# A change to a kernel

A Trainium2 kernel in raw Bass. Each change is traced through the code before it is run; then its result is given, and at the end why.

## The inputs

From the reference program:

~~~python
kernel_name = 'mk_seq_postln_d2_jaxref_r8_107ed4'
~~~

The reference program's inputs, by name, type and shape:

~~~text
L0_attn_x: float32 [16, 256, 128]
L0_attn_W_qkv: float32 [128, 384]
L0_attn_b_qkv: float32 [384]
L0_attn_W_proj: float32 [128, 128]
L0_attn_b_proj: float32 [128]
L0_ffn_q_nw: float32 [255, 128]
L0_ffn_q_nb: float32 [255]
L0_ffn_q_w1: float32 [256, 128, 16]
L0_ffn_q_b1: float32 [256, 16]
L0_ffn_q_w2: float32 [256, 16, 128]
L0_ffn_q_b2: float32 [256, 128]
L0_ffn_k_nw: float32 [255, 128]
L0_ffn_k_nb: float32 [255]
L0_ffn_k_w1: float32 [256, 128, 16]
L0_ffn_k_b1: float32 [256, 16]
L0_ffn_k_w2: float32 [256, 16, 128]
L0_ffn_k_b2: float32 [256, 128]
L0_ffn_v_nw: float32 [255, 128]
L0_ffn_v_nb: float32 [255]
L0_ffn_v_w1: float32 [256, 128, 16]
L0_ffn_v_b1: float32 [256, 16]
L0_ffn_v_w2: float32 [256, 16, 128]
L0_ffn_v_b2: float32 [256, 128]
L0_ffn_f_nw: float32 [255, 128]
L0_ffn_f_nb: float32 [255]
L0_ffn_f_w1: float32 [256, 128, 16]
L0_ffn_f_b1: float32 [256, 16]
L0_ffn_f_w2: float32 [256, 16, 128]
L0_ffn_f_b2: float32 [256, 128]
L1_attn_Wg: float32 [128, 128]
L1_attn_bg: float32 [128]
L1_attn_Wv: float32 [128, 128]
L1_attn_bv: float32 [128]
L1_attn_Wd: float32 [128, 128]
L1_attn_bd: float32 [128]
L1_ffn_Wqkv: float32 [6, 128, 3072]
L1_ffn_q_scale: float32 [6, 64]
L1_ffn_k_scale: float32 [6, 64]
L1_ffn_Wo: float32 [6, 1024, 128]
L1_ffn_ln_g: float32 [6, 128]
L1_ffn_ln_b: float32 [6, 128]
L1_ffn_W1: float32 [6, 128, 682]
L1_ffn_b1: float32 [6, 682]
L1_ffn_W2: float32 [6, 341, 128]
L1_ffn_b2: float32 [6, 128]
~~~

## The kernel

This version passes the check below. Parts that the changes do not touch are left out, as marked.

~~~python
from contextlib import ExitStack
import numpy as np
import concourse.bass as bass
from concourse import mybir
F32 = mybir.dt.float32
BF16 = mybir.dt.bfloat16
F32R = mybir.dt.float32r
U32 = mybir.dt.uint32
I32 = mybir.dt.int32
ALU = mybir.AluOpType
ACT = mybir.ActivationFunctionType
AX_X = mybir.AxisListType.X
# ... lines 13 to 33 left out
def causal_attention(nc, dram, X, rows_dram):
    with ExitStack() as ctx:
        def sb(name, shape, dt=F32):
            return ctx.enter_context(nc.sbuf_tensor("a_" + name, shape, dt))
# ... lines 38 to 72 left out
        banks = [ctx.enter_context(nc.psum_tensor(f"a_bank{i}", [128, 512], F32)) for i in range(8)]
        names = """w_in memset_done bias_done xf_ready qk_done first_ready rest_ready second_ready split_ready v_done v_ready
# ... lines 75 to 78 left out
        def wait(eng, name, seq, per=1, part=None):
            if isinstance(seq, int) and not 0 <= seq < SEQS:
# ... lines 81 to 85 left out
        def live(seq):
            return not isinstance(seq, int) or 0 <= seq < SEQS
# ... lines 88 to 100 left out
        def _(sp):
            for dst, name in ((Wqk, "A_Wqk"), (Wv, "A_Wv"), (Wp, "A_Wp"), (qk_bias, "A_qk_bias"), (later, "A_later"),
                              (p_bias, "A_p_bias"), (neg_ident, "neg_ident")):
                sp.dma_start(dst[:], dram[name]).then_inc(s["w_in"], 16)
            sp.dma_start(v_bias[:], dram["A_v_bias"].partition_broadcast(128)).then_inc(s["w_in"], 16)
            for dst, name in ((ident_b, "ident_b"), (mask_q, "mask_q"), (mask_k, "mask_k")):
                sp.dma_start(dst[:], dram[name]).then_inc(s["w_in"], 16)
# ... lines 108 to 113 left out
        def _(pe):
            pe.wait_ge(s["w_in"], 16 * n_loads)
# ... lines 116 to 138 left out
            def score_bank(bank, mask, left, right, rows, i, j, left_late, right_late, par, done):
# ... lines 140 to 143 left out
                at = slice(64 * (i % 2), 64 * (i % 2) + rows)
                for n, g in enumerate(gs):
                    mm = nc.tensor.matmul(bank[:, width * n:width * n + width], left[at, par, 2 * g + i // 2, left_late],
                                          right[at, par, 2 * g + i // 2, right_late], start=False, stop=n == len(gs) - 1,
                                          skip_group_check=True)
                mm.then_inc(s[done], 1)
            def scores(k, par, job):
# ... lines 151 to 161 left out
                if j == 0:
                    score_bank(banks[job % 4], mask_q[:, 128:256], qs, ks, A_ROWS, i, j, slice(0, 128), slice(0, 128), par, "s_done")
                else:
                    score_bank(banks[job % 4], mask_q[:], qs, ks, A_ROWS, i, j, slice(128, 256), slice(0, 256), par, "s_done")
            def scores_turned(p, was, job):
# ... lines 167 to 175 left out
                if j == 0:
                    score_bank(banks[job % 4], mask_k[:, 0:128], ks, qs, A_AUG, i, j, slice(128, 256), slice(128, 256), was, "st_done")
                else:
                    score_bank(banks[job % 4], mask_k[:], ks, qs, A_AUG, i, j, slice(0, 128), slice(0, 256), was, "st_done")
            def attend(t, par, quarter):
                if not live(t):
                    return
                gp, what, g = quarter // 4, quarter // 2 % 2, quarter % 2
# ... lines 184 to 191 left out
                bank, at, G = banks[6 + what], 256 * g, 2 * gp + g
                for tile in range(2):
                    for i in range(4):
                        w = ones[:] if what else V[:, par, tile, 4 * G + i, :]
                        rhs = PTa[:, par, i, G, :] if tile == 0 else PTb[:, par, i, G, :]
                        mm = nc.tensor.matmul(bank[32 * i:32 * i + 32, at + 128 * tile:at + 256], w, rhs,
# ... lines 198 to 249 left out
        def _(act):
            act.wait_ge(s["bias_done"], 1)
            act.wait_ge(s["memset_done"], 5)
            def first_piece(k, job):
# ... lines 254 to 257 left out
                for g in range(2):
                    G = 2 * (job % 4) + g
# ... lines 260 to 304 left out
        def _(pool):
# ... lines 306 to 326 left out
            def slot(k, par):
                if live(k):
                    wait(pool, "qk_done", k - 2, 8)
                    wait(pool, "v_done", k - 2)
                    pool.sem_inc(s["gate"], 1)
# ... lines 332 to 337 left out
        def _(dve):
            dve.wait_ge(s["w_in"], 16 * n_loads)
# ... lines 340 to 342 left out
            def rest_of(k, job):
# ... lines 344 to 350 left out
                for g in range(2):
                    G = 2 * (job % 4) + g
                    cols = slice(256 * g, 256 * g + 256)
# ... lines 354 to 378 left out
            def pieces_of_maxima(k):
# ... lines 380 to 386 left out
                nc.vector.tensor_tensor(mx_rest[:, 0], mx[:], piece(0), ALU.subtract).then_inc(s["piece_ready"], 1)
# ... lines 388 to 390 left out
                nc.vector.tensor_tensor(mx_rest[:, 1], mx_rest[:, 0], piece(1), ALU.subtract).then_inc(s["piece_ready"], 1)
# ... lines 392 to 422 left out
            def centred(t):
# ... lines 424 to 427 left out
                nc.vector.tensor_tensor(xc[:], r[:], banks[7][:, 0:T], ALU.subtract).then_inc(s["xc_ready"], 1)
# ... lines 429 to 498 left out
CHUNKS = 32
CHUNK_LEAVES = LEAVES // CHUNKS
SLOTS = 64
SG = 4
# ... lines 503 to 507 left out
SRING = 2
# ... lines 509 to 515 left out
def standardise(nc, dram, X, XN):
    with ExitStack() as ctx:
        def sb(name, shape, dt=F32):
            return ctx.enter_context(nc.sbuf_tensor("n_" + name, shape, dt))
# ... lines 520 to 571 left out
        def _(dve):
            def centre(b):
# ... lines 574 to 576 left out
                nc.vector.tensor_tensor(xc[:, b % 4, :].rearrange("p (s t) -> p s t", t=T), X[:, BATCH * b:BATCH * b + BATCH, PAD:],
                                        ps[:, b % 2, :].rearrange("p (s t) -> p s t", t=T), ALU.subtract).then_inc(s["xc_ready"], 1)
# ... lines 579 to 590 left out
def routed_feed_forwards(nc, dram, src, modules, act_func, rows_dram, out_dram, scattered, gathered, bias_dram, table, pos):
    with ExitStack() as ctx:
        n_mod = len(modules)
        tag = modules[0][0]
        def sb(name, shape, dt=F32):
            return ctx.enter_context(nc.sbuf_tensor(f"{tag}_{name}", shape, dt))
# ... lines 597 to 631 left out
        pos_i = sb("pos_i", [128, NT], U32)
        pos_row = sb("pos_row", [128, NT], U32)
        pos_slot = sb("pos_slot", [128, NT], U32)
# ... lines 635 to 654 left out
        py = ctx.enter_context(nc.psum_tensor(f"{tag}_ps_y", [128, 512], F32))
        names = """consts_in nodes_in memset_done rows_done rows_ready node_ready bits_done bits_ready match_done onehot_ready
            oc_done oc_ready cnt_done before_ready place_ready count_ready row_ready small restart_set tiles_ready chunk_ready pos_ready mod_ready
            in0 in1 w_in0 w_in1 w_in2 bias_in bias_split bias_out b_in mask_in w1_ready b_ready xt_done xt_ready oh_ready hid_done hm_ready
            out_done y_ready y_out0 y_out1 gate_pool""".split()
# ... lines 660 to 665 left out
        def leaf_rows(m):
            first = CHUNK_LEAVES * PIECES
            return slice(32 * m, 32 * m + first), slice(32 * m + first, 32 * m + 32)
# ... lines 669 to 678 left out
        def live(q):
            return not isinstance(q, int) or 0 <= q < n_steps
# ... lines 681 to 683 left out
        def _(sp):
# ... lines 685 to 693 left out
            def load_weights(m):
                name, _, half = modules[m]
                quarter = CHUNKS // 4
                for part in range(4):
                    at = CHUNKS * half + quarter * part
                    sp.dma_start(table[:, at:at + quarter, :], dram[name + "_w"][:, quarter * part:quarter * part + quarter, :])\
                        .then_inc(s[f"w_in{m}"], 16)
# ... lines 701 to 735 left out
        def _(pe):
            pe.wait_ge(s["consts_in"], 16 * len(consts))
            pe.wait_ge(s["memset_done"], 5)
            def build_rows(k):
                if k >= 2:
                    pe.wait_ge(s["rows_ready"], k - 1)
                for t in range(4):
                    at = 512 * k + 128 * t
                    mm = nc.tensor.transpose(ph[:, k % 2, 128 * t:128 * t + 128], src[:, at:at + 128], ident[:])
# ... lines 745 to 778 left out
            def turn(q, u):
                r, at = u // 2 % SRING, SG * (u % 2)
                quad = q // UNROLL if isinstance(q, int) else (q - u) // UNROLL
                pe.wait_ge(s[f"in{r}"], 16 * quad + 16)
                if not isinstance(q, int) or q >= 1:
                    pe.wait_ge(s["xt_ready"], q)
                    pe.wait_ge(s["oh_ready"], q)
                for j in range(SG):
                    nc.tensor.transpose(px[:, 128 * j:128 * j + 128], xrow[:, r, at + j, 0:D], ident[:])
                for j in range(SG):
                    mm = nc.tensor.matmul(pl[0:BROWS, 128 * j:128 * j + 128], xrow[:, r, at + j, D:ROW].bitcast(BF16), ident_b[:],
                                          start=True, stop=True)
                mm.then_inc(s["xt_done"], 1)
            def hidden(q, u):
# ... lines 793 to 796 left out
                if not isinstance(q, int) or q >= 2:
                    pe.wait_ge(s["hm_ready"], q - 1)
                for j in range(SG):
                    cols = slice(128 * j, 128 * j + 128)
                    nc.tensor.matmul(ph[:, u % 2, cols], W1[:, u % 2, j, :], xT[:, u % 2, cols], start=j == 0, stop=False,
                                     skip_group_check=True)
                for j in range(SG):
                    cols = slice(128 * j, 128 * j + 128)
# ... lines 805 to 807 left out
            def second(q, u, packed):
                pe.wait_ge(s["hm_ready"], q + 1)
                if not isinstance(q, int) or q >= 1:
                    pe.wait_ge(s["y_ready"], q)
                for j in range(SG):
                    cols = slice(128 * j, 128 * j + 128)
                    w = table[:, bass.ds(field(packed, j), 1), 128:256].rearrange("p o n -> p (o n)")
                    nc.tensor.matmul(py[:, cols], hm[:, u % 2, cols], w, start=j == 0, stop=False, skip_group_check=True)
                for j in range(SG):
                    cols = slice(128 * j, 128 * j + 128)
# ... lines 818 to 836 left out
            def step(q, u):
                packed = None
                if live(q - 2):
                    packed = pe.value_load(chunk_no[0:1, bass.ds(q - 2, 1)], min_val=0, max_val=64 ** SG - 1)
# ... lines 841 to 848 left out
        def _(act):
# ... lines 850 to 863 left out
            def turned(q, u):
                act.wait_ge(s["xt_done"], q + 1)
                if not isinstance(q, int) or q >= 2:
                    act.wait_ge(s["hid_done"], q - 1)
                nc.scalar.activation(xT[:, u % 2, :], px[:], ACT.Copy).then_inc(s["xt_ready"], 1)
                if not isinstance(q, int) or q >= 4:
                    act.wait_ge(s["out_done"], q - 3)
                nc.scalar.activation(ohT[:, u, :], pl[0:BROWS, :], ACT.Copy).then_inc(s["oh_ready"], 1)
            def hidden(q, u):
                act.wait_ge(s["hid_done"], q + 1)
                if not isinstance(q, int) or q >= 2:
                    act.wait_ge(s["out_done"], q - 1)
                nc.scalar.activation(hm[:, u % 2, :], ph[:, u % 2, :], act_func).then_inc(s["hm_ready"], 1)
            def outputs(q, u):
                act.wait_ge(s["out_done"], q + 1)
                k, odd = u // 2, u % 2
                if odd == 0 and (not isinstance(q, int) or q >= 4):
                    quad = q // UNROLL if isinstance(q, int) else (q - u) // UNROLL
# ... lines 882 to 897 left out
        def _(pool):
            pool.sem_inc(s["mod_ready"], 1)
# ... lines 900 to 907 left out
            for m in range(n_mod):
# ... lines 909 to 912 left out
                nc.gpsimd.tensor_tensor(rest, source, bias_parts[:, m, 0, :], ALU.subtract).then_inc(s["bias_split"], 1)
# ... lines 914 to 916 left out
                nc.gpsimd.tensor_tensor(rest, rest, bias_parts[:, m, 1, :], ALU.subtract).then_inc(s["bias_split"], 1)
                pool.wait_ge(s["bias_split"], 5 * m + 4)
                nc.gpsimd.tensor_copy(bias_parts[:, m, 2, :], rest).then_inc(s["bias_split"], 1)
            def scatter(m):
# ... lines 921 to 928 left out
                for t in range(NT):
                    nc.gpsimd.indirect_dma_start(rows_dram[m], bass.IndirectOffsetOnAxis(ap=pos[:, m, t:t + 1], axis=0),
                                                 rows[:, t, :], None).then_inc(scattered[m], 16)
            def gather(m):
# ... lines 933 to 936 left out
                for t in range(NT):
                    nc.gpsimd.indirect_dma_start(modules[m][1][:, t, :], None, out_dram[m],
                                                 bass.IndirectOffsetOnAxis(ap=pos[:, m, t:t + 1], axis=0)).then_inc(gathered[m], 16)
# ... lines 940 to 948 left out
        def _(dve):
            dve.sem_inc(s["place_ready"], 1)
            dve.sem_inc(s["pos_ready"], 1)
# ... lines 952 to 954 left out
            def nodes_of(m):
                nc.vector.tensor_copy(node_now[:], nodes[:, bass.ds(m, 1), :].rearrange("p o n -> p (o n)")).then_inc(s["node_ready"], 1)
                nc.vector.tensor_copy(node_b_now[:], node_b[:, bass.ds(m, 1), :].rearrange("p o n -> p (o n)")).then_inc(s["node_ready"], 1)
# ... lines 958 to 970 left out
            def positions(m):
                for h in range(2):
                    dve.wait_ge(s["cnt_done"], 2 * m + h + 1)
                    half = slice(16 * h, 16 * h + 16)
# ... lines 975 to 987 left out
                nc.vector.tensor_tensor(tiles_at[:], tiles_end[:], tiles_f[:], ALU.subtract).then_inc(s["count_ready"], 1)
# ... lines 989 to 999 left out
                nc.vector.tensor_scalar(pos_slot[:], pos_i[:], 7, WIDE - 1, ALU.logical_shift_right, ALU.bitwise_and).then_inc(s["row_ready"], 1)
                nc.vector.tensor_scalar(pos_row[:], pos_i[:], 127, 3, ALU.bitwise_and, ALU.logical_shift_left).then_inc(s["row_ready"], 1)
                nc.vector.tensor_scalar(pos_i[:], pos_i[:], 0xFFFFFC00, None, ALU.bitwise_and).then_inc(s["row_ready"], 1)
# ... lines 1003 to 1005 left out
                nc.vector.tensor_tensor(pos[:, bass.ds(m, 1), :].rearrange("p o t -> p (o t)"), pos_row[:], pos_i[:], ALU.bitwise_or)\
                    .then_inc(s["pos_ready"], 1)
            def chunks_of_slots(m):
# ... lines 1009 to 1015 left out
                nc.vector.tensor_tensor(chunk_at[:], chunk_at[:], table_base[:, bass.ds(m, 1), :].rearrange("p o t -> p (o t)"), ALU.add)\
# ... lines 1017 to 1022 left out
                nc.vector.tensor_copy(chunk_no[:, bass.ds(m * SGROUPS, SGROUPS)], chunk_sum[:]).then_inc(s["chunk_ready"], 1)
# ... lines 1024 to 1035 left out
            def slot_weights(m, q, u):
                if not isinstance(q, int) or q >= 2:
                    dve.wait_ge(s["hid_done"], q - 1)
                if not isinstance(q, int) or q >= 4:
                    dve.wait_ge(s["out_done"], q - 3)
                packed = dve.value_load(chunk_no[0:1, bass.ds(q, 1)], min_val=0, max_val=64 ** SG - 1)
                for j in range(SG):
                    nc.vector.tensor_copy(W1[:, u % 2, j, :], table[:, bass.ds(field(packed, j), 1), 0:128].rearrange("p o n -> p (o n)"))\
                        .then_inc(s["w1_ready"], 1)
                    leaf = (packed >> 6 * j) & (CHUNKS - 1)
                    nc.vector.tensor_copy(B_slot[:, u, j, :], B[32 * m:32 * m + 32, bass.ds(leaf, 1), :].rearrange("p o n -> p (o n)"))\
# ... lines 1047 to 1049 left out
            for m in range(n_mod):
                dve.wait_ge(s[f"w_in{m}"], 64)
# ... lines 1052 to 1058 left out
def gather_rows(nc, target, source, pos, m, arrived):
    for t in range(NT):
        nc.gpsimd.indirect_dma_start(target[:, t, :], None, source, bass.IndirectOffsetOnAxis(ap=pos[:, m, t:t + 1], axis=0))\
            .then_inc(arrived[t // (NT // PARTS)], 16)
def leaf_attention(nc, dram, XN, Q, K, V, v_dram, pos, v_arrived):
    with ExitStack() as ctx:
        def sb(name, shape, dt=F32):
            return ctx.enter_context(nc.sbuf_tensor("t_" + name, shape, dt))
# ... lines 1067 to 1093 left out
        def _(pe):
            pe.wait_ge(s["ident_in"], 16)
            def turned(k):
                if k >= 2:
                    pe.wait_ge(s["qk_ready"], k - 1)
                for n, rows in enumerate((Q, K)):
                    for t in range(2):
                        at = 256 * n + 128 * t
                        mm = nc.tensor.transpose(ps_qk[:, k % 2, at:at + 128], rows[:, 2 * k + t, :], ident[:])
# ... lines 1103 to 1112 left out
            def weights_turned(k):
# ... lines 1114 to 1116 left out
                for tq in range(2):
                    for tk in range(2):
                        at = T * tk + 128 * tq
                        mm = nc.tensor.transpose(ps_t[:, k % 2, at:at + 128], Pn[:, k % 2, tq, 128 * tk:128 * tk + 128], ident[:])
# ... lines 1121 to 1194 left out
def add_and_norm(nc, dram, X, Y, tag, leaf=None, kept=None, out=None, s_out=None):
    with ExitStack() as ctx:
        def sb(name, shape, dt=F32):
            return ctx.enter_context(nc.sbuf_tensor(f"{tag}_{name}", shape, dt))
# ... lines 1199 to 1293 left out
        def _(dve):
# ... lines 1295 to 1306 left out
            def centre(b):
# ... lines 1308 to 1311 left out
                nc.vector.tensor_tensor(xc[:, b % 4, :], r[:, b % 3, :], ps[:, b % 2, :], ALU.subtract).then_inc(s["xc_ready"], 1)
# ... lines 1313 to 1326 left out
def fast_feedforward_block(nc, dram, X, rows_dram, out_dram, scattered, gathered, arrived, bias_dram):
    with ExitStack() as ctx:
# ... lines 1329 to 1331 left out
        pos = ctx.enter_context(nc.sbuf_tensor("b_pos", [128, 3, NT], U32))
        half = CHUNKS // 2
# ... lines 1334 to 1385 left out
def gated_scan(nc, dram, X, X0, kept):
    with ExitStack() as ctx:
        def sb(name, shape, dt=F32):
            return ctx.enter_context(nc.sbuf_tensor("c_" + name, shape, dt))
# ... lines 1390 to 1405 left out
        names = """w_in memset_done gates_done gate_ready u_ready a_ready h_ready r_ready mean_done xc_ready
# ... lines 1407 to 1420 left out
        def _(sp):
            sp.dma_start(W[:], dram["C_W"]).then_inc(s["w_in"], 16)
            sp.dma_start(bias[:], dram["C_bias"]).then_inc(s["w_in"], 16)
# ... lines 1424 to 1428 left out
        def _(pe):
            pe.wait_ge(s["w_in"], 32)
# ... lines 1431 to 1450 left out
        def _(act):
            act.wait_ge(s["memset_done"], 2)
            act.wait_ge(s["w_in"], 32)
# ... lines 1454 to 1470 left out
        def _(pool):
            nc.gpsimd.memset(eps[:], 1e-5).then_inc(s["memset_done"], 1)
            nc.gpsimd.memset(mean_w[:], 1.0 / 128).then_inc(s["memset_done"], 1)
            def slot(k, par, cur, prev, pprev):
                p = k - 1
                if prev:
# ... lines 1477 to 1482 left out
                    pool.sem_inc(s["gate"], 1)
                    nc.gpsimd.tensor_copy(X[:, p, PAD:], X0[:, bass.ds(p * T, T)]).then_inc(s["copied"], 1)
            run(pool, slot)
        @block.vector
        def _(dve):
            def slot(k, par, cur, prev, pprev):
                p = k - 1
                if prev:
                    seq_wait(dve, "mean_done", p)
                    if pprev:
                        seq_wait(dve, "x_ready", k - 2)
                    nc.vector.tensor_tensor(xc[:], r[:, 1 - par, :], ps_mean[:, 0:T], ALU.subtract).then_inc(s["xc_ready"], 1)
                if cur:
                    seq_wait(dve, "gate_ready", k, 3)
                    if prev:
                        seq_wait(dve, "h_ready", p)
                    nc.vector.tensor_tensor(u[:], gate[:, 0, :], gate[:, 1, :], ALU.mult).then_inc(s["u_ready"], 1)
                    nc.vector.tensor_scalar(a[:], gate[:, 2, :], 0.998, 0.001, ALU.mult, ALU.add).then_inc(s["a_ready"], 1)
                    seq_wait(dve, "u_ready", k)
                    seq_wait(dve, "a_ready", k)
                    if prev:
                        seq_wait(dve, "r_ready", p)
                    nc.vector.tensor_tensor_scan(h[:], a[:], u[:], 0.0, ALU.mult, ALU.add).then_inc(s["h_ready"], 1)
                    seq_wait(dve, "h_ready", k)
                    if pprev:
                        seq_wait(dve, "mean_done", k - 2)
                    nc.vector.tensor_tensor(r[:, par, :], X[:, k, PAD:], h[:], ALU.add).then_inc(s["r_ready"], 1)
                if prev:
                    seq_wait(dve, "std_ready", p)
                    nc.vector.reciprocal(rstd[:], std[:]).then_inc(s["rstd_ready"], 1)
                    seq_wait(dve, "rstd_ready", p)
                    nc.vector.tensor_tensor(X0[:, bass.ds(p * T, T)], xc[:], rstd[:], ALU.mult).then_inc(s["x_ready"], 1)
            run(dve, slot)
def layouts_c(i):
    return {"C_W": np.stack([np.asarray(i["L1_attn_W" + n]).T for n in "gvd"], 1),
            "C_bias": np.stack([np.asarray(i["L1_attn_b" + n]) for n in "gvd"], 1)}
LAYERS = 6
TILES = LAYERS * SEQS * 2
HEADS = 16
DH = 64
WIN = 32
INNER = HEADS * DH
HP = HEADS // 2
HID = 341
HCH = 3
HROWS = [128, 128, HID - 256]
# ... lines 1529 to 1535 stand in the diff
def local_attention_layers(nc, dram, X, XM):
    with ExitStack() as ctx:
        def sb(name, shape, dt=F32):
# ... lines 1539 to 1545 stand in the diff
        W1g = sb("d_W1g", [128, HID])
        W2 = sb("d_W2", [128, HCH, 128])
        vecs_n = sb("d_vecs_n", [128, 2])
        vecs_g = sb("d_vecs_g", [128, HCH])
        vecs_a = sb("d_vecs_a", [128, HCH + 1])
        qkscale = sb("d_qkscale", [128, 2, DH])
        rot_const = sb("d_rot_const", [128, 2, 2, 2, DH])
        rot = sb("d_rot", [128, 2, 2, 2, DH])
        mask = sb("d_mask", [128, 2, DH], BF16)
        ident_b = sb("d_ident_b", [128, 128], BF16)
        ident = sb("d_ident", [128, 128])
        centre = sb("d_centre", [128, 128])
        mean_w = sb("d_mean_w", [128, 128])
        eps = sb("d_eps", [128, 1])
        preload = sb("d_preload", [128, 3])
        xs = sb("d_xs", [128, 128])
        xs_large = sb("d_xs_large", [128, 128])
        xs_rest = sb("d_xs_rest", [128, 128])
        xs_high = sb("d_xs_high", [128, 2, 128], F32R)
        xs_low = sb("d_xs_low", [128, 2, 128], F32R)
        sq = sb("d_sq", [128, 2, INNER])
        rs = sb("d_rs", [128, 2, INNER])
        rc = sb("d_rc", [128, 2, 2, INNER])
        W_first = rc[:].rearrange("p a b n -> p (a b n)")[:, 0:W_CHUNKS * 512].rearrange("p (c n) -> p c n", n=512)
        ss = sb("d_ss", [128, 2, HEADS])
        length = sb("d_length", [128, 2, HEADS])
        norm = sb("d_norm", [128, 2, HEADS])
        inv = sb("d_inv", [128, 2, 2, HEADS])
        QT = sb("d_QT", [128, HP, 128])
        KT = sb("d_KT", [128, HP, WIN + 256])
        sc = sb("d_sc", [128, 2, HP, DH])
        mx = sb("d_mx", [128, HEADS])
        P = sb("d_P", [128, HP, 2, DH])
        den = sb("d_den", [128, HEADS])
        rden = sb("d_rden", [128, HEADS])
        PT = sb("d_PT", [128, HP, 128])
        V = sb("d_V", [128, 2, 2, HEAD_COLS])
        VW = sb("d_VW", [128, 2, 4, HEAD_COLS])
        On = sb("d_On", [128, HP, 2, DH])
        OT = sb("d_OT", [128, HP, 128])
        xs2 = sb("d_xs2", [128, 128])
        xsq = sb("d_xsq", [128, 128])
        std = sb("d_std", [128, 128])
        rstd = sb("d_rstd", [128, 128])
        xh = sb("d_xh", [128, 128])
        xn = sb("d_xn", [128, 128])
        G = sb("d_G", [128, HCH, 128])
# ... lines 1593 to 1597 left out
        names = """w_in wo_in w1a_in w1g_in w2_in vecs_n_in vecs_g_in vecs_a_in qks_in consts_in memset_done tables
            w_cut w_low w_split next_cut next_low next_split xs_ready xs_large xs_rest xs_high xs_split
# ... lines 1600 to 1604 left out
            sqrt_loaded gelu_loaded exp_loaded gate_pe gate_pool gate_sp gate_dve""".split()
        s = {n: ctx.enter_context(nc.semaphore("d_" + n)) for n in names}
        ctx.callback(clear_semaphores, nc, s)
        def wait(eng, name, t, ahead=0, per=1, part=None):
            tile = t.k + ahead
            if isinstance(tile, int) and not 0 <= tile < TILES:
                return
            eng.wait_ge(s[name], tile * per + (per if part is None else part))
        class Tile:
            def __init__(self, l, b, par, behind):
# ... lines 1615 to 1618 left out
                if isinstance(self.b, int) and self.b < 0:
                    self.b, self.l = self.b + SEQS, l - 1
                self.seq = self.l * SEQS + self.b
                self.live = not isinstance(self.k, int) or 0 <= self.k < TILES
                self.first = isinstance(self.b, int) and self.b == 0 and self.par == 0
                self.edge = isinstance(self.k, int)
        class FlatTile:
            def __init__(self, seq, par, behind):
                self.k = seq * 2 + par - behind
                self.par = (par - behind) % 2
                self.seq = seq + (par - behind) // 2
                self.l = self.k >> 5
                self.live, self.first, self.edge = True, True, False
        def wait_spread(eng, t):
            if not isinstance(t.seq, int) or 0 <= t.seq < LAYERS * SEQS:
                n = 16 * SPREADS[t.par]
                eng.wait_ge(s[f"vw_in{t.par}"], t.seq * n + n)
        def wait_earlier_spread(eng, t):
            if t.par == 1:
                eng.wait_ge(s["vw_in0"], t.seq * 16 * SPREADS[0] + 16 * SPREADS[0])
            elif not (isinstance(t.seq, int) and t.seq == 0):
                eng.wait_ge(s["vw_in1"], t.seq * 16 * SPREADS[1])
        def run(eng, slot):
            def sequence(l, b):
                for par in range(2):
                    slot(lambda behind: Tile(l, b, par, behind))
            def layer(l):
                for b in range(UNROLLED):
                    sequence(l, b)
                with eng.Fori(UNROLLED, SEQS) as b:
                    sequence(l, b)
            layer(0)
            with eng.Fori(1, LAYERS) as l:
                layer(l)
            for b in range(UNROLLED):
                sequence(LAYERS, b)
        def run_flat(eng, slot):
            def peeled(l, b):
                for par in range(2):
                    slot(lambda behind: Tile(l, b, par, behind))
            for b in range(UNROLLED):
                peeled(0, b)
            with eng.Fori(UNROLLED, LAYERS * SEQS) as seq:
                for par in range(2):
                    slot(lambda behind: FlatTile(seq, par, behind))
            for b in range(UNROLLED):
                peeled(LAYERS, b)
# ... lines 1666 to 1674 stand in the diff
            return ps[:].rearrange("p a n -> p (a n)")
        block = ctx.enter_context(nc.Block())
        @block.sync
        def _(sp):
            sp.dma_start(ident[:], dram["ident"]).then_inc(s["consts_in"], 16)
            sp.dma_start(rot_const[:], dram["rotary"]).then_inc(s["consts_in"], 16)
            sp.dma_start(mask[:], dram["window_mask"]).then_inc(s["consts_in"], 16)
            sp.dma_start(ident_b[:], dram["ident_b"]).then_inc(s["consts_in"], 16)
            sp.dma_start(centre[:], dram["centre"]).then_inc(s["consts_in"], 16)
# ... lines 1684 to 1695 stand in the diff
            def spread(t):
                if not t.live:
                    return
                wait(sp, "v0_ready", t)
                sp.sem_inc(s["gate_sp"], 1)
                wait(sp, "v1_ready", t)
                sp.sem_inc(s["gate_sp"], 1)
                wait(sp, "pv_done", t, -2)
                sp.sem_inc(s["gate_sp"], 1)
                done = s[f"vw_in{t.par}"]
                for odd in range(2):
                    at = 64 * odd
                    if t.par == 1:
                        sp.dma_start(VW[at:at + 32, 1, 0, :], V[96:128, 0, odd, :]).then_inc(done, 16)
                    sp.dma_start(VW[at + 32:at + 64, t.par, 0, :], V[0:32, t.par, odd, :]).then_inc(done, 16)
                    sp.dma_start(VW[at:at + 64, t.par, 2, :], V[32:96, t.par, odd, :]).then_inc(done, 16)
                sp.dma_start(VW[64:128, t.par, 1, :], V[0:64, t.par, 1, :]).then_inc(done, 16)
                sp.dma_start(VW[0:64, t.par, 3, :], V[64:128, t.par, 0, :]).then_inc(done, 16)
            def slot(tile):
                spread(tile(2))
                t = tile(2)
                if t.live and t.first:
                    sp.wait_ge(s["tables"], 8 * t.l + 8)
                    sp.sem_inc(s["gate_sp"], 1)
                    load_scales(t.l + 1)
                load_next_part(tile(0))
                t = tile(3)
                if t.live and t.first:
                    wait(sp, "proj_done", t, -1)
                    sp.sem_inc(s["gate_sp"], 1)
                    sp.dma_start(Wo[:], of_layer("Wo", t.l).rearrange("o (h p) n -> p (o h) n", p=128)).then_inc(s["wo_in"], 16)
                t = tile(4)
                if t.live and t.first:
                    wait(sp, "upg_done", t, -1)
                    sp.sem_inc(s["gate_sp"], 1)
                    sp.dma_start(W1g[:], of_layer("W1", t.l)[:, :, HID:].rearrange("o p n -> p (o n)")).then_inc(s["w1g_in"], 16)
                t = tile(5)
                if t.live and t.first:
                    wait(sp, "xn_ready", t, -1)
                    sp.sem_inc(s["gate_sp"], 1)
                    wait(sp, "upa_done", t, -1)
                    sp.sem_inc(s["gate_sp"], 1)
                    sp.dma_start(vecs_n[:], of_layer("vecs_n", t.l).rearrange("o p n -> p (o n)")).then_inc(s["vecs_n_in"], 16)
                    sp.dma_start(W1a[:], of_layer("W1", t.l)[:, :, 0:HID].rearrange("o p n -> p (o n)")).then_inc(s["w1a_in"], 16)
                t = tile(6)
                if t.live and t.first:
                    wait(sp, "g_ready", t, -1, HCH)
                    sp.sem_inc(s["gate_sp"], 1)
                    sp.dma_start(vecs_g[:], of_layer("vecs_g", t.l).rearrange("o p n -> p (o n)")).then_inc(s["vecs_g_in"], 16)
                    wait(sp, "down_done", t, -1)
                    sp.sem_inc(s["gate_sp"], 1)
                    sp.dma_start(W2[:], of_layer("W2", t.l).rearrange("o p c n -> p (o c) n")).then_inc(s["w2_in"], 16)
                    wait(sp, "x_ready", t, -1)
                    sp.sem_inc(s["gate_sp"], 1)
                    sp.dma_start(vecs_a[:], of_layer("vecs_a", t.l).rearrange("o p n -> p (o n)")).then_inc(s["vecs_a_in"], 16)
            sp.dma_start(W_first, dram["Wqkv"][0]).then_inc(s["w_in"], 16)
            load_scales(0)
            run(sp, slot)
            sp.wait_ge(s["w_in"], 16 * (LAYERS * W_PARTS + 1))
            sp.wait_ge(s["qks_in"], 16 * (LAYERS + 1))
        @block.tensor
        def _(pe):
            pe.wait_ge(s["consts_in"], 80)
            pe.wait_ge(s["memset_done"], 6)
            def weights(w_part, t, c):
                if t.edge:
                    return w_part[:, t.l % 2 * W_CHUNKS + c, :]
                return w_part[:, bass.ds((t.l & 1) * W_CHUNKS + c, 1), :].rearrange("p o n -> p (o n)")
            def product(t, target, what):
                c = CHUNK_OF[what]
                if t.edge:
# ... lines 1767 to 1773 stand in the diff
                mm.then_inc(s[f"{what}_done"], 1)
            def queries(t, j):
                if not t.live:
                    return
                if j == 1:
                    wait(pe, "g_ready", t, -6, HCH)
                    if t.edge:
                        wait(pe, "kt_ready", t, -2)
                        wait(pe, "v1_ready", t, -2)
                        wait(pe, "rq1_ready", t, -1)
                else:
                    wait(pe, "v0_ready", t, -1)
                product(t, q_pair[:, j, :], f"q{j}")
            def keys(t, j):
                if not t.live:
                    return
                if j == 0:
                    wait(pe, "h_ready", t, -7, HCH)
                    if t.edge:
                        wait(pe, "sk0_ready", t, -1)
                else:
                    wait(pe, "rk1_ready", t, -1)
                product(t, k_pair[:, j, :], f"k{j}")
            def values(t, j):
                if not t.live:
                    return
                if j == 0:
                    wait(pe, "kt_ready", t, -1)
                    if t.edge:
                        wait(pe, "sq0_ready", t)
                else:
                    wait(pe, "rq1_ready", t, 1)
                    if t.edge:
                        wait(pe, "g_ready", t, -5, HCH)
                        wait(pe, "kt_ready", t, -1)
                product(t, v_pair[:, j, :], f"v{j}")
            def turn(ps, source, done):
                for hp in range(HP):
                    mm = nc.tensor.transpose(ps[:, hp // 4, (hp % 4) * 128:(hp % 4) * 128 + 128], source(hp), ident[:])
                mm.then_inc(s[done], 1)
            def queries_turned(t):
                if not t.live:
                    return
                wait(pe, "finq_ready", t)
                wait(pe, "on_ready", t, -2)
                wait(pe, "std_ready", t, -4)
                if t.edge:
# ... lines 1821 to 1832 left out
            def scores(t):
# ... lines 1834 to 1840 left out
                pe.sem_inc(s["gate_pe"], 1)
# ... lines 1842 to 1844 left out
                at = 128 * t.par
                for hp in range(HP):
                    for odd in range(2):
                        rows = slice(64 * odd, 64 * odd + 64)
                        for w in range(4):
                            mm = nc.tensor.matmul(
                                s_pair[WIN * w:WIN * w + WIN, odd, hp * DH:hp * DH + DH],
                                QT[rows, hp, WIN * w:WIN * w + WIN],
                                KT[rows, hp, at + WIN * w:at + WIN * w + 2 * WIN], start=False, stop=hp == HP - 1,
# ... lines 1854 to 1867 left out
            def attend(t):
# ... lines 1869 to 1872 left out
                pe.sem_inc(s["gate_pe"], 1)
                for hp in range(HP):
                    for odd in range(2):
                        rows = slice(64 * odd, 64 * odd + 64)
# ... lines 1877 to 1983 left out
        def _(act):
# ... lines 1985 to 2007 left out
            def take_keys_turned(t):
# ... lines 2009 to 2012 left out
                at = WIN + 128 * t.par
                nc.scalar.activation(KT[:, :, at:at + 128], kt_pair[:].rearrange("p a (h t) -> p (a h) t", t=128), ACT.Copy)\
# ... lines 2015 to 2105 left out
        def _(pool):
# ... lines 2107 to 2113 left out
            def two_halves(t, target, source, ready):
                for half in range(2):
                    if half:
                        wait(pool, ready, t, per=2, part=1)
                    pool.sem_inc(s["gate_pool"], 1)
                    rows = slice(64 * half, 64 * half + 64)
                    nc.gpsimd.tensor_copy(target[rows], columns(source, t, half)[rows]).then_inc(s[ready], 1)
            def shifted_input(t):
                if not t.live:
                    return
                if not (isinstance(t.l, int) and t.l == 0):
                    wait(pool, "x_ready", t, -32)
                wait(pool, "xs_split", t, -1)
                wait(pool, "addq_ready", t, -1, 2)
                two_halves(t, xs, X, "xs_ready")
            def split_input(t):
                if not t.live:
                    return
                wait(pool, "xs_ready", t, per=2)
                wait(pool, "v1_done", t, -2)
                pool.sem_inc(s["gate_pool"], 1)
                nc.gpsimd.tensor_scalar(xs_large[:], xs[:], 4097.0, None, ALU.mult).then_inc(s["xs_large"], 1)
                wait(pool, "xs_large", t)
                nc.gpsimd.tensor_tensor(xs_rest[:], xs_large[:], xs[:], ALU.subtract).then_inc(s["xs_rest"], 1)
                wait(pool, "xs_rest", t)
                nc.gpsimd.tensor_tensor(xs_high[:, t.par, :], xs_large[:], xs_rest[:], ALU.subtract).then_inc(s["xs_high"], 1)
                wait(pool, "xs_high", t)
                nc.gpsimd.tensor_tensor(xs_low[:, t.par, :], xs[:], xs_high[:, t.par, :].bitcast(F32), ALU.subtract).then_inc(s["xs_split"], 1)
            def add_sine_part(t, half, qk):
                if not t.live:
                    return
                wait(pool, f"r{qk}0_ready", t)
                wait(pool, f"r{qk}1_ready", t)
                if qk == "k":
                    wait(pool, "xs_ready", t, 1, 2)
                halves = lambda flat: flat.rearrange("p (h a d) -> p h a d", a=2, d=DH // 2)
                own, other = halves(rc[:, t.par, half, :]), halves(rs[:, half, :])
                for a in range(2):
                    nc.gpsimd.tensor_tensor(own[:, :, a, :], own[:, :, a, :], other[:, :, 1 - a, :], ALU.add).then_inc(s[f"add{qk}_ready"], 1)
            def unit_length(t, half, qk):
                if not t.live:
                    return
                wait(pool, "inv_ready", t)
                wait(pool, f"add{qk}_ready", t, 0, 2)
                if qk == "q":
                    wait(pool, "xs2_ready", t, -4, 2)
                nc.gpsimd.tensor_tensor(heads(rc[:, t.par, half, :]), heads(rc[:, t.par, half, :]),
                                        inv[:, t.par, half, :].unsqueeze(2).to_broadcast([128, HEADS, DH]), ALU.mult)\
                    .then_inc(s[f"fin{qk}_ready"], 1)
            def shifted_middle(t):
                if not t.live:
                    return
                wait(pool, "xm_ready", t)
                wait(pool, "mean_done", t, -1)
                wait(pool, "xs_split", t, 5)
                wait(pool, "addk_ready", t, 4, 2)
# ... lines 2170 to 2175 stand in the diff
                shifted_middle(tile(7))
# ... lines 2177 to 2182 stand in the diff
        def _(dve):
            dve.wait_ge(s["consts_in"], 80)
            dve.wait_ge(s["memset_done"], 6)
            def tables(t):
                if not (t.live and t.first):
                    return
                dve.wait_ge(s["qks_in"], 16 * t.l + 16)
                wait(dve, "rk1_ready", t, -1)
                for half in range(2):
                    for par in range(2):
                        for cs in range(2):
                            nc.vector.tensor_tensor(rot[:, par, half, cs, :], rot_const[:, par, half, cs, :],
                                                    qkscale[:, half, :], ALU.mult).then_inc(s["tables"], 1)
                dve.wait_ge(s["tables"], 8 * t.l + 8)
            def split_weights(t, whats):
                if not (t.live and t.first and isinstance(t.l, int)):
                    return
                dve.wait_ge(s["w_in"], 16)
                for what in whats:
                    c = CHUNK_OF[what]
                    if c:
                        dve.wait_ge(s["w_split"], c)
                    nc.vector.tensor_scalar(W_cut[:].bitcast(U32), W_first[:, c, :].bitcast(U32), 0xFFFFF000, None, ALU.bitwise_and)\
                        .then_inc(s["w_cut"], 1)
                    dve.wait_ge(s["w_cut"], c + 1)
                    nc.vector.tensor_tensor(W_low[:, c, :], W_first[:, c, :], W_cut[:], ALU.subtract).then_inc(s["w_low"], 1)
# ... lines 2209 to 2228 stand in the diff
                ps = (q_pair, k_pair)[half]
                wait(dve, f"{qk}{j}_done", t)
                wait(dve, f"t{qk}_done", t, -2)
                wait(dve, f"add{qk}_ready", t, -1, 2)
                if j == 1:
                    wait(dve, f"s{qk}1_ready", t)
                cols = slice(512 * j, 512 * j + 512)
                for cs, target in ((0, rc[:, t.par, half, cols]), (1, rs[:, half, cols])):
                    ins = nc.vector.tensor_tensor(heads(target), heads(ps[:, j, :]),
                                                  rot[:, t.par, half, cs, :].unsqueeze(1).to_broadcast([128, HP, DH]), ALU.mult)
                ins.then_inc(s[f"r{qk}{j}_ready"], 1)
            def squared_lengths(t, half, qk):
                if not t.live:
                    return
                wait(dve, f"s{qk}0_ready", t)
                wait(dve, f"s{qk}1_ready", t)
                wait(dve, "len_ready", t, -1)
                nc.vector.tensor_reduce(ss[:, half, :], heads(sq[:, half, :]), AX_X, ALU.add).then_inc(s[f"ss{qk}_ready"], 1)
            def inverse_lengths(t):
                if not t.live:
                    return
                wait(dve, "len_ready", t)
                nc.vector.tensor_scalar(norm[:], length[:], 1e-12, None, ALU.max).then_inc(s["norm_ready"], 1)
                wait(dve, "norm_ready", t)
                wait(dve, "finq_ready", t, -2)
                wait(dve, "fink_ready", t, -2)
                nc.vector.reciprocal(inv[:, t.par], norm[:]).then_inc(s["inv_ready"], 1)
            def row_maxima(t):
                if not t.live:
                    return
                wait(dve, "s_done", t)
                wait(dve, "sc_ready", t, -1)
                nc.vector.tensor_reduce(mx[:], s_pair[:].rearrange("p a (h n) -> p (a h) n", n=DH), AX_X, ALU.max)\
                    .then_inc(s["mx_ready"], 1)
            def centred_scores(t):
                if not t.live:
                    return
                wait(dve, "mx_ready", t)
                wait(dve, "p_ready", t, -1)
                nc.vector.tensor_tensor(sc[:].rearrange("p a h n -> p (a h) n"), s_pair[:].rearrange("p a (h n) -> p (a h) n", n=DH),
                                        mx[:].unsqueeze(2).to_broadcast([128, HEADS, DH]), ALU.subtract)\
                    .then_inc(s["sc_ready"], 1)
            def denominators(t):
                if not t.live:
                    return
                wait(dve, "p_ready", t)
                nc.vector.tensor_reduce(den[:], P[:].rearrange("p h a d -> p (h a) d"), AX_X, ALU.add).then_inc(s["den_ready"], 1)
# ... lines 2276 to 2318 left out
            def slot(tile):
# ... lines 2320 to 2326 left out
                next_cut(tile(0))
# ... lines 2328 to 2331 left out
                split_weights(tile(0), ("q1", "k0", "q0", "k1", "v0", "v1"))
# ... lines 2333 to 2338 left out
def constants():
    half = np.arange(0, DH, 2, dtype=np.float32)
# ... lines 2341 to 2351 left out
    for par in range(2):
        rows = slice(128 * par, 128 * par + 128)
# ... lines 2354 to 2358 left out
    seen = (slot >= query) & (slot <= query + WIN)
# ... lines 2360 to 2363 left out
def layouts_d(i):
# ... lines 2365 to 2367 left out
    chunks = {"q0": w[:, :, 0, 0], "q1": w[:, :, 0, 1], "k0": w[:, :, 1, 0], "k1": w[:, :, 1, 1], "v0": v[:, :, 0], "v1": v[:, :, 1]}
# ... lines 2369 to 2426 left out
~~~

## The check

Each version is built for the chip and then run in the instruction-level simulator with its race detector on. The run must end, and the outputs must be finite and agree with the reference within bounds. A version can fail by a data race, a semaphore race, a deadlock, NaN or inf, wrong values, a read of memory that it has not written, or a refusal by the build. The simulator fills memory that was never written with NaN and refuses most reads of bytes that still belong to an earlier tile.

## Change 1, to the kernel above

~~~diff
--- before.py
+++ after.py
@@ -1529,7 +1529,7 @@
 HEAD_COLS = HP * DH
 CHUNK_OF = {"q1": 0, "k0": 1, "q0": 2, "k1": 3, "v0": 4, "v1": 5}
 W_CHUNKS = len(CHUNK_OF)
-W_PARTS = 12
+W_PARTS = 16
 W_PART = W_CHUNKS * 512 // W_PARTS
 SPREADS = (6, 8)
 UNROLLED = 4
@@ -1539,7 +1539,8 @@
             return ctx.enter_context(nc.sbuf_tensor(name, shape, dt))
         W_high = sb("d_W_high", [128, 2 * W_CHUNKS, 512], F32R)
         W_low = sb("d_W_low", [128, 2 * W_CHUNKS, 512], F32R)
-        W_stage = sb("d_W_stage", [128, W_PART])
+        W_stage = sb("d_W_stage", [128, 2 * W_PART])
+        W_next = sb("d_W_next", [128, 2 * W_PART])
         W_cut = sb("d_W_cut", [128, 512])
         Wo = sb("d_Wo", [128, HP, 128])
         W1a = sb("d_W1a", [128, HID])
@@ -1666,9 +1667,11 @@
         def columns(stream, t, shift=0):
             lo = PAD + 128 * t.par - shift
             return stream[:, t.b, lo:lo + 128]
+        def turn_of(n):
+            return slice(n % 2 * W_PART, n % 2 * W_PART + W_PART) if isinstance(n, int) else bass.ds((n & 1) * W_PART, W_PART)
         def next_part(w, t):
-            at = ((t.l + 1) & 1) * (W_CHUNKS * 512) + (t.b - UNROLLED) * W_PART
-            return w[:].rearrange("p c n -> p (c n)")[:, bass.ds(at, W_PART)]
+            half = (t.l + 1) % 2 if isinstance(t.l, int) else (t.l + 1) & 1
+            return w[:].rearrange("p c n -> p (c n)")[:, bass.ds(half * (W_CHUNKS * 512) + t.b * W_PART, W_PART)]
         def heads(flat):
             return flat.rearrange("p (h d) -> p h d", d=DH)
         def flat_pair(ps):
@@ -1684,12 +1687,13 @@
             def of_layer(name, l):
                 return dram[name][bass.ds(l, 1)]
             def load_next_part(t):
-                if isinstance(t.b, int) or t.par:
-                    return
-                sp.wait_ge(s["next_split"], t.l * W_PARTS + t.b - UNROLLED + 1)
+                if not t.live or t.par:
+                    return
+                n = t.l * W_PARTS + t.b
+                sp.wait_ge(s["next_split"], n + 1)
                 sp.sem_inc(s["gate_sp"], 1)
                 whole = of_layer("Wqkv", t.l + 1).rearrange("o p c n -> p (o c n)")
-                sp.dma_start(W_stage[:], whole[:, bass.ds((t.b - UNROLLED) * W_PART, W_PART)]).then_inc(s["w_in"], 16)
+                sp.dma_start(W_stage[:, turn_of(n)], whole[:, bass.ds(t.b * W_PART, W_PART)]).then_inc(s[f"w_in"], 16)
             def load_scales(l):
                 sp.dma_start(qkscale[:], of_layer("qk_scale", l).rearrange("o a d -> (o a d)").partition_broadcast(128)
                              .rearrange("p (a d) -> p a d", a=2)).then_inc(s["qks_in"], 16)
@@ -1767,7 +1771,9 @@
                     if t.first:
                         pe.wait_ge(s["w_split"], c + 1)
                 elif what == "q1":
-                    pe.wait_ge(s["next_split"], t.l * W_PARTS + 1)
+                    pe.wait_ge(s["next_split"], t.l * W_PARTS)
+                elif what == "v1":
+                    pe.wait_ge(s["next_split"], t.l * W_PARTS + 2)
                 wait(pe, "xs_split", t)
                 for n, (x_part, w_part) in enumerate(((xs_high, W_high), (xs_high, W_low), (xs_low, W_high))):
                     mm = nc.tensor.matmul(target, x_part[:, t.par, :], weights(w_part, t, c), start=n == 0, stop=n == 2)
@@ -2170,6 +2176,16 @@
                 wait(pool, "addq_ready", t, 4, 2)
                 wait(pool, "fink_ready", t, 3)
                 two_halves(t, xs2, XM, "xs2_ready")
+            def next_weights(t):
+                if not t.live or t.par:
+                    return
+                n = t.l * W_PARTS + t.b
+                pool.wait_ge(s["next_cut"], n + 1)
+                pool.sem_inc(s["gate_pool"], 1)
+                cut = W_next[:, turn_of(n)]
+                nc.gpsimd.tensor_tensor(next_part(W_low, t), W_stage[:, turn_of(n)], cut, ALU.subtract).then_inc(s["next_low"], 1)
+                nc.gpsimd.tensor_copy(next_part(W_high, t), cut).then_inc(s["next_split"], 1)
+            pool.sem_inc(s["next_split"], 2)
             def slot(tile):
                 add_sine_part(tile(3), 1, "k")
                 split_input(tile(2))
@@ -2177,6 +2193,7 @@
                 unit_length(tile(3), 0, "q")
                 unit_length(tile(3), 1, "k")
                 add_sine_part(tile(2), 0, "q")
+                next_weights(tile(4))
                 shifted_input(tile(1))
             run(pool, slot)
         @block.vector
@@ -2209,20 +2226,15 @@
                     dve.wait_ge(s["w_low"], c + 1)
                     nc.vector.tensor_copy(W_high[:, c, :], W_cut[:]).then_inc(s["w_split"], 1)
                 dve.wait_ge(s["w_split"], W_CHUNKS)
-            dve.sem_inc(s["next_split"], 1)
             def next_cut(t):
-                if isinstance(t.b, int) or t.par:
-                    return
-                n = t.l * W_PARTS + t.b - UNROLLED
-                dve.wait_ge(s["w_split"], W_CHUNKS)
+                if not t.live or t.par:
+                    return
+                n = t.l * W_PARTS + t.b
                 dve.wait_ge(s["w_in"], n * 16 + 32)
                 dve.wait_ge(s["next_split"], n + 1)
                 dve.sem_inc(s["gate_dve"], 1)
-                nc.vector.tensor_scalar(W_cut[:, 0:W_PART].bitcast(U32), W_stage[:].bitcast(U32), 0xFFFFF000, None, ALU.bitwise_and)\
-                    .then_inc(s["next_cut"], 1)
-                dve.wait_ge(s["next_cut"], n + 1)
-                nc.vector.tensor_tensor(next_part(W_low, t), W_stage[:], W_cut[:, 0:W_PART], ALU.subtract).then_inc(s["next_low"], 1)
-                nc.vector.tensor_copy(next_part(W_high, t), W_cut[:, 0:W_PART]).then_inc(s["next_split"], 1)
+                nc.vector.tensor_scalar(W_next[:, turn_of(n)].bitcast(U32), W_stage[:, turn_of(n)].bitcast(U32), 0xFFFFF000, None,
+                                        ALU.bitwise_and).then_inc(s["next_cut"], 1)
             def rotated(t, half, qk, j):
                 if not t.live:
                     return
~~~

### Trace

1. The diff, in order.
- `W_PARTS` 12 to 16, so `W_PART` is 3072/16 = 192 columns (was 256).
- `W_stage` holds two turns of 192; new `W_next` has the same shape.
- New `turn_of(n)`; `next_part` starts at `t.b * W_PART`, without `UNROLLED`.
- SP `load_next_part` runs for every live tile with `par` 0 and waits `next_split` at n+1.
- PE: the q1 wait drops to `t.l * W_PARTS`; v1 gains a wait at `t.l * W_PARTS + 2`.
- Pool: new `next_weights` for `tile(4)`, and `pool.sem_inc(s["next_split"], 2)`.
- DVE: `next_cut` keeps only the masking; its initial increment, its `w_split` wait and its own `next_cut` wait go.

2. Counts. `self.k >> 5` gives 32 tiles per layer, so 16 sequences, and n = 16l + b runs 0 to 95. Loads number 96, and the closing wait on `w_in` is 16*(96+1) = 1552, equal to 96 loads plus `W_first`. The earlier version did 12 parts for b = 4..15. The source layer t.l+1 reaches 6 both before and after. Columns end at 15*192+192 = 3072. Pool handles n = 95 (tile 190) at slot 194; the epilogue reaches slot 199. Counts agree.

3. Ring reuse. Load n waits `next_split` ≥ n+1. With base 2 this means parts 0..n-2 are finished. Part n-2 used the same turn; Pool's `tensor_copy` for it comes behind Pool's read of `W_stage`, and Pool had waited `next_cut` ≥ n-1, so the DVE read was done. The DVE's write of `W_next[:, turn_of(n)]` has the same wait, which covers both Pool reads of the older cut. Pool's read of `W_stage` follows the DMA through the DVE's `w_in` wait and `next_cut`. For n = 0 and 1 the base of 2 lets both turns start empty. No overwritten turn is found.

4. Can two loads be in flight on `w_in`? The `next_split` wait alone allows load n+1 while load n is still landing. The Trainium skill's DMA page warns that two DMAs sharing one semaphore can satisfy a wait with mixed engine increments. SP's program order matters here: at slot 2n+2, `spread(tile(2))` precedes `load_next_part(tile(0))` and waits `wait(sp, "v1_ready", t)` for tile 2n. PE's `values` for j = 1 waits `wait(pe, "rq1_ready", t, 1)`, which is tile 2n+1. The DVE rotates tile 2n+1 no earlier than its slot 2n+1, as printed `tile` arguments are never negative, so after `next_cut` of slot 2n waited `w_in` ≥ 16n+32. Load n has fully landed before load n+1 is issued. The producer of `v1_ready` is left out; it drains the v1 product.

5. The first load is a separate case: load 0 now flies beside `W_first`, and `split_weights` waits only `w_in` ≥ 16. In the DVE's slot, `next_cut(tile(0))` stands before `split_weights(tile(0), ...)`, and for n = 0 it waits 32, the sum of both. Load 1 needs tile 0's v1, hence split weights, hence that wait. The wait at 16 is therefore already covered.

6. Does the new Pool work close a cycle? DVE slot 2n waits for part n-2, in Pool slot 2n, where it follows the waits for tiles 2n-2, 2n-3 and 2n-7. The load awaited by that cut already stands behind `spread` of tile 2n-2, which needs `rq1_ready` of tile 2n-1. That needs `xs_split` of 2n-1, written by Pool in slot 2n+1, past all of slot 2n. The earlier version carried this dependency in its later sequences with the same slot positions, so it is satisfiable. The added Pool wait, `next_cut` ≥ n-1 in slot 2n, concerns DVE slot 2n-4. It points backwards; no cycle.

7. PE waits, first tile of layer l. `next_split` ≥ 16l means all but the last two parts: columns 0 to 14*192 = 2688. Chunks q1, k0, q0, k1, v0 end at 2560. Chunk v1 spans 2560 to 3072 and its wait 16l+2 covers all parts. For l = 1 the values are 16 and 18; for l = 5, 80 and 82. In layer 0 the q1 wait is at 0, passed at once, and v1's 2 is met by Pool's increment. The last part of the preceding layer is done in Pool slot 32l+2, while v1 of tile 32l already needs `rq1_ready` of 32l+1, that is, Pool slot 32l+3. The waits cannot hang. Epilogue edge tiles skip these waits but follow, in PE order, tiles that took them.

8. Part 0 of layer l now comes four sequences earlier and overwrites the half read by layer l-1. Could PE still be reading? Pool slot 32l+4 runs `split_input` of tile 32l+2 first, with `wait(pool, "v1_done", t, -2)`: v1 of tile 32l is complete. Matmuls complete in program order per the skill's TensorE page, and tile 32l-1's products come before it. For l = 1, Pool slot 36 waits `v1_done` ≥ 33. In layer 0 the target is half 1, unused so far, while `split_weights` fills half 0. This write is ordered.

9. W_low versus `next_split`: only the copy increments the awaited semaphore, and the low-part subtraction precedes it on Pool. The GPSIMD page denies a barrier between different cores, but each core finishes its share of one instruction before starting the next, and completion of the copy needs all eight. No partition crosses cores. Reads of W_low are thus covered.

10. Operands. Pool reads and writes SBUF only; F32R outputs from Pool already occur in `xs_high`. The F32 cut subtracted from F32 `W_stage` matches the old arithmetic. `bass.ds` on integers appears in `of_layer`, and the dynamic `& 1` form is already used. SBUF grows 2 KiB; the total cannot be formed from the printed lines. `W_cut` now belongs only to the first layer's split, so dropping the `w_split` wait exposes nothing.

11. Forecast: no fault is met. The riskiest access is the pair of loads sharing `w_in`, closed by SP's `v1_ready` wait ahead of each load from load 1 on together with PE's `rq1_ready` wait; next is the early overwrite of the old weight half, closed by `v1_done` in `split_input`. Space and the unseen slot lines remain as residual doubt.

Verdict before the run: it passes the check (chance of passing: 84 in 100).

### Result

The version passed the check. It also gave the right result on a Trainium2 chip.

## Why change 1 passed

A near version failed with a data race:

~~~text
RaceCondition: Serialization hazard (Pool instruction with Q7 core 0 reading SBUF partitions 64-79 then Pool instruction with Q7 core 4 reading SBUF partitions 64-79): the earlier instruction is Pool instruction #551 and engine Pool is only synchronized with Pool instructions through #550 when the current instruction issues; two Q7 cores both reading, or both writing, the same 16 SBUF partitions at the same time can corrupt data and hang the Pool engine (seen on trn2 hardware). Make the Pool engine wait for the earlier instruction's completion before it issues the current one.
Earlier instruction:
[cut]
~~~

From that version to this one:

~~~diff
--- before.py
+++ after.py
@@ -2194,6 +2194,6 @@
                 unit_length(tile(3), 1, "k")
                 add_sine_part(tile(2), 0, "q")
+                next_weights(tile(4))
                 shifted_input(tile(1))
-                next_weights(tile(4))
             run(pool, slot)
         @block.vector
~~~

The place where it could break is the Pool queue beside `two_halves`. Its second copy uses `rows = slice(64 * half, 64 * half + 64)`, so the operand starts at partition 64 and Q7 core 0 serves partitions 64-79. A 128-partition instruction gives those partitions to core 4. The deciding rule comes from the message: two cores must not both read, or both write, the same 16 partitions without a Pool wait between; the hazard is real on trn2.

In the near version `next_weights(tile(4))` stood directly after `shifted_input(tile(1))`. Its only wait before the subtraction is on `next_cut`, a DVE count, so nothing awaits the second `xs` copy. Instruction #551 is likely that copy, and the later one likely the `next_weights` subtraction.

Here `next_weights` stands before `shifted_input`. For tile s-1, copied in slot s, the next full-width Pool instruction comes in slot s+1 behind `wait(pool, "xs_ready", t, 1, 2)` in `add_sine_part(tile(3), 1, "k")`: tile s-2 plus 1 is s-1, both halves. For tile 0, where `tile(3)` is not yet live in slot 2, `wait(pool, "xs_ready", t, per=2)` in `split_input` does the same. The other direction also holds: the second half waits for the first, which follows `next_weights` on every core. The `xs2` copies are closed likewise by `wait(pool, "xs2_ready", t, -4, 2)` in `unit_length`.

The trace in hindsight. The forecast was right.

The real danger was not examined, however. Step 9 applied core ownership only to the subtraction and copy inside `next_weights`, both starting at partition 0, where "No partition crosses cores" holds. The neighbouring 64-partition copies in `shifted_input` were left out, so the position of the call went unchecked. Steps 4 and 8 decided the forecast, by ordering the loads and the early overwrite.

Step 4 rested on left-out lines for the producer of `v1_ready` and the DVE slot. The result settles the space doubt of step 10 and the residual doubt about unseen slot lines in step 11.

To carry over. When a Pool instruction is added or moved next to one whose operand starts at another partition, check that a Pool wait on the earlier instruction's completion or an explicit Pool drain (a draining barrier includes one) stands between them wherever different Q7 cores would both read, or both write, the same 16 partitions.
